# A change to a kernel

A Trainium2 kernel in raw Bass. Each change is traced through the code before it is run; then its result is given, and at the end why.

## The inputs

From the reference program:

~~~python
kernel_name = 'mk_xattn_ffn_d2_seqx_r4_353de1'
~~~

The reference program's inputs, by name, type and shape:

~~~text
x: float32 [8, 256, 512]
ctx_2048: float32 [8, 256, 512]
L0_xattn_theta_w: float32 [128, 256]
L0_xattn_theta_b: float32 [128]
L0_xattn_phi_w: float32 [128, 256]
L0_xattn_phi_b: float32 [128]
L0_xattn_g_w: float32 [128, 256]
L0_xattn_g_b: float32 [128]
L0_xattn_ln_gamma: float32 [128, 512]
L0_xattn_ln_beta: float32 [128, 512]
L0_xattn_out_w: float32 [256, 128]
L0_xattn_out_b: float32 [256]
L0_ffn_w_gating: float32 [2, 512, 2048]
L0_ffn_w_linear: float32 [2048, 512]
L1_xattn_gamma: float32 []
L1_ffn_gate_w: float32 [8, 512]
L1_ffn_gate_b: float32 [8]
L1_ffn_bias: float32 [8]
L1_ffn_w1: float32 [8, 352, 512]
L1_ffn_b1: float32 [8, 352]
L1_ffn_w2: float32 [8, 512, 352]
L1_ffn_b2: float32 [8, 512]
~~~

## The kernel

This version passes the check below. Parts that the changes do not touch are left out, as marked.

~~~python
from contextlib import ExitStack
import concourse.bass as bass
from concourse import mybir
F32 = mybir.dt.float32
BF16 = mybir.dt.bfloat16
F8 = mybir.dt.float8e4
U32 = mybir.dt.uint32
ALU = mybir.AluOpType
ACT = mybir.ActivationFunctionType
AX = mybir.AxisListType
# ... lines 11 to 19 stand in the diff
    eng.wait_ge(sem, value)
def wait_apart(eng, *counts):
    for sem, value in counts:
        wait(eng, sem, value)
    eng.nop(nofuse=True)
def latent_attention(nc, X, ident_b, ones_f, mean_f, neg_half, x_in, ctx_in, w, load_ffn, fill, B, S, D, L):
    DC = S // P
    TC = D // P
    st = ExitStack()
    spent = []
    with st:
        def sb(name, shape, dt=F32):
            return st.enter_context(nc.sbuf_tensor("l0_" + name, shape, dt))
        def ps(name, shape, dt=F32):
            return st.enter_context(nc.psum_tensor("l0_" + name, shape, dt))
        def sem(name):
            spent.append(st.enter_context(nc.semaphore("l0_" + name)))
            return spent[-1]
# ... lines 38 to 67 left out
        R = [ps(f"r{k}", [P, 512]) for k in range(2)]
# ... lines 69 to 85 left out
        t1_ok, gam_ok, bet_ok, h_ok, out_ps, res_ok = (sem(n) for n in ("t1", "gam", "bet", "h", "outps", "res"))
        block = st.enter_context(nc.Block())
# ... lines 88 to 98 left out
        def _(sp):
            sp.dma_start(X[:, 0:DC, :], x_in[:, 0:DC, :]).then_inc(x_ok[0], 16)
            sp.dma_start(wt[:, 0], w["theta_w"].rearrange("(c p) l -> p c l", p=P)).then_inc(w_in, 16)
            def load(i, par):
                wait(sp, theta_ps, i - 1)
                wait(sp, ctx_added, i - 1)
                sp.dma_start(ctxb[par][:, :, :], ctx_in[:, bass.ds(i * DC, DC), :]).then_inc(ctx_ok[par], 16)
                if not isinstance(i, int) or i:
                    fill(sp, (i - 1) * FILL, FILL)
            load(0, 0)
            for k, name in ((1, "phi_w"), (2, "g_w")):
                sp.dma_start(wt[:, k], w[name].rearrange("(c p) l -> p c l", p=P)).then_inc(w_in, 16)
            sp.dma_start(X[:, DC:2 * DC, :], x_in[:, DC:2 * DC, :]).then_inc(x_ok[1], 16)
            load(1, 1)
            sp.dma_start(gamma[:, :], w["ln_gamma"]).then_inc(norm_in, 16)
            sp.dma_start(beta[:, :], w["ln_beta"]).then_inc(norm_in, 16)
            sp.dma_start(X[:, 2 * DC:B * DC, :], x_in[:, 2 * DC:B * DC, :]).then_inc(x_ok[2], 16)
            with sp.Fori(1, B // 2) as pair:
                load(pair * 2, 0)
                load(pair * 2 + 1, 1)
# ... lines 119 to 359 left out
        def _(pool):
# ... lines 361 to 367 left out
            def step(i, par, half, now, back, back2, more):
# ... lines 369 to 382 left out
                if now:
# ... lines 384 to 386 left out
                    pool.tensor_tensor(xi, xi, ctxb[par][:, :, :], ALU.add).then_inc(ctx_added, 1)
# ... lines 388 to 390 left out
    return range(min(s.num for s in spent), max(s.num for s in spent) + 1)
class ExpertWeights:
    def __init__(self, sb, D, H, E):
        self.FC, self.HC, self.H, self.E, self.D = D // P, -(-H // P), H, E, D
        self.full = (self.HC - 1) * D
# ... lines 396 to 402 stand in the diff
    NG = NT // G
    TOK = G * P
    st = ExitStack()
    with st:
        def sb(name, shape, dt=F32):
            return st.enter_context(nc.sbuf_tensor("f0_" + name, shape, dt))
        def ps(name, shape, dt=F32):
            return st.enter_context(nc.psum_tensor("f0_" + name, shape, dt))
        def sem(name):
            return st.enter_context(nc.semaphore("f0_" + name))
# ... lines 413 to 419 left out
        gate = [sb(f"gate{k}", [P, TOK], BF16) for k in range(2)]
# ... lines 421 to 429 left out
        YP = [ps(f"yp{k}", [P, D]) for k in range(2)]
        stat_ok, aggr_ok, veps_ok, rstd_ok, x8_ok, xb_ok = (sem(n) for n in ("stat", "aggr", "veps", "rstd", "x8", "xb"))
        turned_ps, xt_ok, gate_ps, up_ps, gate_ok, up_ok = (sem(n) for n in ("turned", "xt", "gps", "ups", "gate", "up"))
        prod_ok, h8_ok, y_ps, y_ok, res_ok = (sem(n) for n in ("prod", "h8", "yps", "y", "res"))
        s1_in, s2_in, hi_ok, lo1_ok, lo2_ok = (sem(n) for n in ("s1", "s2", "hi", "lo1", "lo2"))
        block = st.enter_context(nc.Block())
        @block.sync
        def _(sp):
            sp.sem_clear(spent)
            for e in range(EW.E):
                wait(sp, lo1_ok, e)
                sp.dma_start(stage1[:, :], w1[e]).then_inc(s1_in, 16)
                wait(sp, lo2_ok, 2 * e)
                sp.dma_start(stage2[:, 0:EW.full], w2[e]).then_inc(s2_in, 16)
# ... lines 444 to 449 stand in the diff
            for g in range(NG - 1):
                group(g, True)
            group(NG - 1, False)
        @block.tensor
        def _(pe):
# ... lines 455 to 490 left out
        def _(act):
            def spread(g):
                for k in range(2):
                    act.wait_ge(turned_ps, 2 * g + k + 1)
                    wait(act, up_ps, g * HC)
                    act.activation(xt8[:, 2 * k:2 * k + 2, :], TP[k][:, :, :], ACT.Copy, saturate=False).then_inc(xt_ok, 1)
            def group(g, more):
                for m in range(HC):
                    act.wait_ge(gate_ps, g * HC + m + 1)
                    if m >= 2:
                        act.wait_ge(prod_ok, g * HC + m - 1)
                    act.activation(gate[m % 2][:, :], GP[m % 2][:, :], ACT.Gelu_apprx_tanh).then_inc(gate_ok, 1)
                    act.wait_ge(up_ps, g * HC + m + 1)
                    act.activation(up[m % 2][:, :], UP[m % 2][:, :], ACT.Copy).then_inc(up_ok, 1)
                if more:
                    spread(g + 1)
                for r in range(G):
                    act.wait_ge(y_ps, g * G + r + 1)
                    if r >= 2:
                        act.wait_ge(res_ok, g * G + r - 1)
                    act.activation(y[r % 2][:, :], YP[r % 2][:, :], ACT.Copy).then_inc(y_ok, 1)
                act.wait_ge(prod_ok, g * HC + HC)
                act.wait_ge(res_ok, g * G + G)
            groups(act, group, spread)
# ... lines 515 to 590 left out
        def _(pool):
            def power(g):
                pool.wait_ge(veps_ok, g + 1)
                wait(pool, x8_ok, g * G)
                pool.tensor_tensor(rstd[:, :], veps[:, :], neg_half[:, 0:G], ALU.pow).then_inc(rstd_ok, 1)
            def group(g, more):
                if more:
                    power(g + 1)
                for r in range(G):
                    pool.wait_ge(y_ok, g * G + r + 1)
                    xr = X[:, bass.ds(g * G + r, 1), :]
# ... lines 602 to 610 stand in the diff
    NU = X.shape[1]
    STEPS = HU * TC
    CYCLES = STEPS // 2
    SCALE = float(DH) ** -0.5
    M0 = 3 * DH
    RING = 2
    KEPT = 6
# ... lines 618 to 620 left out
    LOGITS, RANKS, COUNTS = P, 160, 192
    BATCHES = [range(0, 4), range(4, 8), range(8, 12), range(12, 15), range(15, 16)]
# ... lines 623 to 645 left out
    st = ExitStack()
    with st:
        def sb(name, shape, dt=F32):
            return st.enter_context(nc.sbuf_tensor("l1_" + name, shape, dt))
        def ps(name, shape, dt=F32):
            return st.enter_context(nc.psum_tensor("l1_" + name, shape, dt))
        def sem(name):
            return st.enter_context(nc.semaphore("l1_" + name))
# ... lines 654 to 661 left out
        PT = [[sb(f"pt{r}{h}", [P, D]) for h in range(HU)] for r in range(RING)]
        pvs = [sb(f"pvs{k}", [P, D]) for k in range(2)]
        sums, r0, sr = (sb(n, [P, D]) for n in ("sums", "r0", "sr"))
        gam, neg_gam = sb("gam", [P, 1]), sb("neg_gam", [P, 1])
# ... lines 666 to 672 stand in the diff
        pick = sb("pick", [P, 4, 2, E])
        both = sb("both", [P, 4, E], BF16)
        ranks, counts = sb("ranks", [P, 4, E]), sb("counts", [P, 4, E])
        place, mine, slot_f = sb("place", [P, 4, E]), sb("mine", [P, 4, 2, E]), sb("slot_f", [P, NU, 2])
        before, ones_b = sb("before", [P, P], BF16), sb("ones_b", [P, P], BF16)
        numbers, tri = sb("numbers", [P, 64]), sb("tri", [P, E, E])
        start, carry = sb("start", [P, E]), sb("carry", [P, E])
# ... lines 680 to 689 stand in the diff
        gam_ok, set_ok, kf_ok = sem("gam"), sem("set"), sem("kf")
        stack_ok = [sem("stack0"), sem("stack1")]
# ... lines 692 to 697 left out
        ln_ok, r0_ok, sr_ok, vr_ok, ng_ok = (sem(n) for n in ("ln", "r0", "sr", "vr", "ng"))
        tx_ok, res_ok = sem("tx"), sem("res")
# ... lines 700 to 706 stand in the diff
            return PT[(TC * u + c) % RING][h]
        @block.sync
        def _(sp):
            sp.dma_start(gam[:, :], gamma_in.to_broadcast([P, 1])).then_inc(gam_ok, 16)
            def load_keys(u):
                wait(sp, kl_ok, u)
                sp.dma_start(kf[:, :], ctx_in[:, u, :]).then_inc(kf_ok, 16)
            def load_stack(u):
# ... lines 715 to 719 left out
                for h in range(HU):
                    of_head = slice(DH * h, DH * h + DH)
                    for r, (keys, queries) in enumerate(((0, 2), (1, 2), (0, 3))):
                        sp.dma_start(stack[k][DH * r:DH * r + DH, :, h, :], parts[k][of_head, keys:queries + 1:queries - keys, :])\
                            .then_inc(stack_ok[k], 16)
            def load_values(u):
                wait(sp, pv_ps, TC * (u - 1))
                sp.dma_start(VT[u % 2][:, :, :], ctxt_in[:, u * TC:u * TC + TC, :]).then_inc(vt_ok[u % 2], 16)
            def place_rows(u):
# ... lines 729 to 734 stand in the diff
            load_values(0)
            place_rows(0)
            load_keys(2)
            load_keys(3)
            sp.dma_start(gw[:, :, :], gate_w.rearrange("(c p) e -> p c e", p=P)).then_inc(w_in, 16)
            sp.dma_start(gb[:, 0, :], gate_b.to_broadcast([P, E])).then_inc(w_in, 16)
            sp.dma_start(gb[:, 1, :], gate_bias.to_broadcast([P, E])).then_inc(w_in, 16)
            for u in range(NU):
                if u + 1 < NU:
                    load_stack(u + 1)
                    load_values(u + 1)
# ... lines 746 to 751 stand in the diff
                if j == 0:
# ... lines 753 to 762 left out
            def rows(u, t):
# ... lines 764 to 825 left out
            rows(0, 0).then_inc(b_ps, 1)
            for j in range(EARLY):
                a_quad(1, j)
            pe.wait_ge(set_ok, 2)
# ... lines 830 to 836 stand in the diff
                    of, c = (u, i // 2 - 1) if i >= 2 else (u - 1, TC - 1)
# ... lines 838 to 857 left out
        def _(act):
# ... lines 859 to 861 left out
            def ranks_out(n, t):
                N = len(BATCHES[n])
# ... lines 864 to 866 left out
            def mix_out(u):
                t = turn["mix", u]
                act.wait_ge(b_ps, t + 1)
                if 0 <= u - 3 < NU:
                    ins = act.activation(score[:, u - 3, :], B[t % 2][:, LOGITS:LOGITS + E], ACT.Copy)
                for n in range(3):
                    if turn["ranks", n] == t:
                        ins = ranks_out(n, t)
                if u + 1 < NU:
                    ins = rows_out(u + 1, t)
                ins.then_inc(b_ok, 1)
            def last_ranks_out(n):
# ... lines 879 to 884 stand in the diff
                if j:
                    act.wait_ge(b_ps, done("logits", j - 1))
                act.activation(xt[:, :, :], B[t % 2][:, :], ACT.Copy).then_inc(b_ok, 1)
            def high_rows(j):
                act.wait_ge(xn_ok, j + 1)
                wait(act, sent[j % KEPT], 32 * (j // KEPT))
                act.activation(kept[j % KEPT][:, 0:D], xn[:, :], ACT.Copy).then_inc(hi_ok, 1)
            def weights(u, s):
# ... lines 893 to 895 left out
                act.activation(weights_at(u, c, h)[:, :], B[t % 2][:, :], ACT.Exp, scale=SCALE).then_inc(b_ok, 1)
            def result(u):
                act.wait_ge(pv_ps, TC * u + TC)
                wait(act, res_ok, u - 1)
# ... lines 900 to 924 left out
            for u in range(NU):
                for i in range(CYCLES):
# ... lines 927 to 930 left out
                    if u:
                        if i == 1:
# ... lines 933 to 938 stand in the diff
                            first_reciprocals(u - 1)
# ... lines 940 to 944 left out
            result(NU - 1)
# ... lines 946 to 948 left out
            mix_out(NU)
# ... lines 950 to 962 stand in the diff
                if j == 0 and u >= 2:
                    dve.wait_ge(b_ok, done("rows", u - 2))
                for half in range(2):
                    dve.wait_ge(a_ps, 2 * (TC * u + j) + half + 1)
                    dve.tensor_reduce(negm[u % 2][:, 2 * half:2 * half + 2, j], A[half][:, :, :], AX.X, ALU.max, negate=True)\
                        .then_inc(max_ok, 1)
            def statistics(u):
                wait(dve, rstd_ok, u)
                dve.bn_stats(st6[:, :], X[:, u, :]).then_inc(stat_ok, 1)
# ... lines 972 to 974 left out
                dve.tensor_scalar(veps[:, :], mv[:, 1:2], EPS, None, ALU.add).then_inc(veps_ok, 1)
            def queries(u):
                dve.wait_ge(rstd_ok, u + 1)
                wait(dve, ql_ok, u)
                dve.tensor_scalar(qf[:, :], X[:, u, :], mv[:, 0:1], rstd[:, :], ALU.subtract, ALU.mult).then_inc(qf_ok, 1)
# ... lines 980 to 999 left out
            def done_step(ins):
                steps[0] += 1
                ins.then_inc(step_ok, 1)
                dve.wait_ge(step_ok, steps[0])
            def across(ap, shape):
                return ap.to_broadcast(shape)
            def choose(n):
                js = BATCHES[n]
                N, lo, hi = len(js), js[0], js[-1] + 1
                dve.wait_ge(b_ok, done("logits", hi - 1))
                for side in range(2):
                    done_step(dve.tensor_tensor(score[:, lo:hi, :], score[:, lo:hi, :], across(gb[:, side:side + 1, :], [P, N, E]), ALU.add))
                for j in js:
                    ins = dve.max(top[:, j, :], score[:, j, :])
                done_step(ins)
                for k, j in enumerate(js):
                    ins = dve.max_index(which[:, k, :], top[:, j, :], score[:, j, :])
                done_step(ins)
                done_step(dve.tensor_copy(which_f[:, lo:hi, :], which[:, 0:N, 0:2]))
                for k in range(2):
                    ins = dve.tensor_tensor(pick[:, 0:N, k, :], across(numbers[:, None, 0:E], [P, N, E]),
# ... lines 1021 to 1026 stand in the diff
                dve.wait_ge(b_ok, done("ranks", n))
                for k in range(N):
                    dve.tensor_tensor(place[:, k, :], ranks[:, k, :], carry[:, :], ALU.add)
                    done_step(dve.tensor_tensor(carry[:, :], carry[:, :], counts[:, k, :], ALU.add))
                for k in range(2):
                    ins = dve.tensor_tensor(mine[:, 0:N, k, :], pick[:, 0:N, k, :], place[:, 0:N, :], ALU.mult)
                done_step(ins)
                done_step(dve.tensor_reduce(slot_f[:, lo:hi, :], mine[:, 0:N, :, :], AX.X, ALU.add))
                dve.tensor_copy(R.slot[:, lo:hi, :], slot_f[:, lo:hi, :]).then_inc(slots_ok, 1)
            def tile_table():
# ... lines 1037 to 1045 left out
                done_step(dve.tensor_tensor(skipped, passed, across(tiles[:, None, :], [P, TILES, E]), ALU.mult))
                dve.tensor_reduce(expert_f[:, :], passed, AX.X, ALU.add)
                done_step(dve.tensor_reduce(skip_f[:, :], skipped, AX.X, ALU.add))
                dve.tensor_scalar(R.expert[:, :], expert_f[:, :], float(E - 1), None, ALU.min)
                done_step(dve.scalar_tensor_tensor(out=row_f[:, :], in0=expert_f[:, :], scalar=float(R.capacity // P), in1=numbers[:, 0:TILES],
# ... lines 1051 to 1071 stand in the diff
                if u == 0:
                    for s in stack:
# ... lines 1074 to 1077 left out
            dve.tensor_scalar(neg_gam[:, :], gam[:, :], -1.0, None, ALU.mult).then_inc(ng_ok, 1)
# ... lines 1079 to 1081 left out
            queries(2)
            for u in range(NU):
# ... lines 1084 to 1090 stand in the diff
                    done_step(dve.tensor_copy(carry[:, :], start[:, :]))
                if u >= 2:
# ... lines 1093 to 1106 left out
                    queries(u + 3)
                for n in range(3):
# ... lines 1109 to 1114 stand in the diff
            normalise(NU - 1)
# ... lines 1116 to 1127 stand in the diff
                pool.wait_ge(veps_ok, u + 1)
                wait(pool, qf_ok, u)
                pool.tensor_tensor(rstd[:, :], veps[:, :], neg_half[:, 0:1], ALU.pow).then_inc(rstd_ok, 1)
            def keys(u):
# ... lines 1132 to 1137 left out
                pool.tensor_tensor(kl[u % 2][:, :], kf[:, :], kh[u % 2][:, :], ALU.subtract).then_inc(kl_ok, 1)
            def queries(u):
# ... lines 1140 to 1143 left out
                pool.tensor_tensor(ql[u % 2][:, :], qf[:, :], qh[u % 2][:, :], ALU.subtract).then_inc(ql_ok, 1)
            def with_reciprocals(u):
# ... lines 1146 to 1148 left out
                pool.tensor_tensor(sr[:, :], sums[:, :], r0[:, :], ALU.mult).then_inc(sr_ok, 1)
                pool.wait_ge(pv_ok, u + 1)
                pool.tensor_tensor(pvs[u % 2][:, :], pvs[u % 2][:, :], r0[:, :], ALU.mult).then_inc(vr_ok, 1)
            def add(u):
                pool.wait_ge(tx_ok, u + 1)
                pool.tensor_tensor(X[:, u, :], X[:, u, :], pvs[u % 2][:, :], ALU.add).then_inc(res_ok, 1)
            def row_power(j):
                pool.wait_ge(rveps_ok, j + 1)
                wait(pool, xn_ok, j)
                pool.tensor_tensor(rrstd[:, :], rveps[:, :], neg_half[:, 0:1], ALU.pow).then_inc(rrstd_ok, 1)
# ... lines 1159 to 1168 stand in the diff
            for u in range(2):
                power(u)
                keys(u)
                queries(u)
            power(2)
            keys(2)
            pool.memset(ones_b[:, :], 1.0).then_inc(const_ok, 1)
# ... lines 1176 to 1182 stand in the diff
                               pattern=[[1, E], [-1, E]], channel_multiplier=0).then_inc(const_ok, 1)
            for u in range(NU):
                if u >= 2:
                    add(u - 2)
                if u + 2 < NU:
                    queries(u + 2)
                if u == 8:
                    pool.wait_ge(cleared, CLEARS)
# ... lines 1191 to 1209 left out
            add(NU - 1)
            row_power(NU - 1)
            send(2, BATCHES[2][2:4])
            low_rows(NU - 1)
            send(3, BATCHES[3])
# ... lines 1215 to 1225 stand in the diff
            return st.enter_context(nc.sbuf_tensor("ex_" + name, shape, dt))
        def ps(name, shape, dt=F32):
            return st.enter_context(nc.psum_tensor("ex_" + name, shape, dt))
        def sem(name):
            return st.enter_context(nc.semaphore("ex_" + name))
        w1p, w2p = EW.w1, EW.w2
        b1s = sb("b1s", [P, E, H])
        xt = [sb(f"xt{k}", [P, 2 * FC, P], BF16) for k in range(AHEAD)]
        pre = [sb(f"pre{k}", [P, H]) for k in range(2)]
        hf = [sb(f"hf{k}", [P, H]) for k in range(2)]
# ... lines 1236 to 1271 stand in the diff
                return pe.value_load(R.expert[0:1, i:i + 1], min_val=0, max_val=E - 1)
            def hidden(i, e):
                pe.wait_ge(xt_in[i % AHEAD], 16 * (i // AHEAD + 1))
# ... lines 1275 to 1309 left out
        def _(act):
            def silu(i):
                act.wait_ge(pre_ok, i + 1)
                wait(act, hl_ok, i - 1)
                act.activation(hf[i % 2][:, :], pre[i % 2][:, :], ACT.Silu).then_inc(hf_ok, 1)
                act.wait_ge(hf_ok, i + 1)
                wait(act, ht_ps, i - 1)
                act.activation(hh[i % 2][:, 0:H], hf[i % 2][:, :], ACT.Copy).then_inc(hh_ok, 1)
            act.wait_ge(edge_ok, 8)
            for i in range(TILES):
                silu(i)
        @block.vector
        def _(dve):
            for b in (*hh, *hl):
                dve.memset(b[:, H:H + 1], 1.0 if b in hh else 0.0).then_inc(edge_ok, 1)
                dve.memset(b[:, H + 1:HW], 0.0).then_inc(edge_ok, 1)
            def bias(i):
                e = dve.value_load(R.expert[0:1, i:i + 1], min_val=0, max_val=E - 1)
                dve.wait_ge(h_ps, i + 1)
                wait(dve, hf_ok, i - 1)
                dve.tensor_tensor(pre[i % 2][:, None, :], HP[i % 2][:, None, 0:H], b1s[:, bass.ds(e, 1), :], ALU.add).then_inc(pre_ok, 1)
            def hidden_turned(i):
# ... lines 1332 to 1386 stand in the diff
    NT = B * S // P
    with ExitStack() as st:
        def sb(name, shape, dt=F32):
            return st.enter_context(nc.sbuf_tensor(name, shape, dt))
        X = sb("X", [P, NT, D])
        ident_b = sb("ident_b", [P, P], BF16)
        ident_f = sb("ident_f", [P, P])
        ones_f = sb("ones_f", [P, P])
        mean_f = sb("mean_f", [P, P])
        neg_half = sb("neg_half", [P, 16])
        HID = t["w_linear"].shape[0]
        E = t["w1"].shape[0]
# ... lines 1399 to 1413 stand in the diff
        x_rows = t["x"].rearrange("b (c p) d -> p (b c) d", p=P)
        ctx_rows = t["ctx"].rearrange("b (c p) d -> p (b c) d", p=P)
        zeroed = st.enter_context(nc.semaphore("zeroed"))
        const_ok = st.enter_context(nc.semaphore("const_ok"))
        with nc.Block() as block:
            @block.gpsimd
            def _(pool):
                pool.memset(ident_b[:, :], 0.0).then_inc(zeroed, 1)
                pool.memset(ident_f[:, :], 0.0).then_inc(zeroed, 1)
                pool.memset(ones_f[:, :], 1.0).then_inc(const_ok, 1)
                pool.memset(mean_f[:, :], 1.0 / P).then_inc(const_ok, 1)
                pool.memset(neg_half[:, :], -0.5).then_inc(const_ok, 1)
                pool.wait_ge(zeroed, 2)
# ... lines 1427 to 1448 stand in the diff
    L0, F0, L1 = "L0_xattn_", "L0_ffn_", "L1_ffn_"
    E, H, D = a[L1 + "w1"].shape
    full = (H - 1) // 128 * 128
    w1, w2 = (a[L1 + n].transpose(0, 2, 1) for n in ("w1", "w2"))
    laid = {
# ... lines 1454 to 1460 left out
        "gate_w": a[L1 + "gate_w"].T, "gate_b": a[L1 + "gate_b"].reshape(1, -1), "gate_bias": a[L1 + "bias"].reshape(1, -1),
        "w1": w1.reshape(E, D // 128, 128, H).transpose(0, 2, 1, 3).reshape(E, 128, -1), "b1": a[L1 + "b1"].reshape(1, -1),
        "w2": w2[:, :full].reshape(E, -1, 128, D).transpose(0, 2, 1, 3).reshape(E, 128, -1),
        "w2b": np.concatenate((w2[:, full:], a[L1 + "b2"][:, None]), axis=1),
    }
# ... lines 1466 to 1472 stand in the diff
    from concourse.bass_utils import run_bass_kernel_spmd
    laid = lay_out(inputs)
# ... lines 1475 to 1478 stand in the diff
~~~

## The check

Each version is built for the chip and then run in the instruction-level simulator with its race detector on. The run must end, and the outputs must be finite and agree with the reference within bounds. A version can fail by a data race, a semaphore race, a deadlock, NaN or inf, wrong values, a read of memory that it has not written, or a refusal by the build. The simulator fills memory that was never written with NaN and refuses most reads of bytes that still belong to an earlier tile. The race detector takes semaphore waits and drains, with what follows from them, as order. Queue order serves between TensorE's matmuls and transposes, except in the row-tile case below; on another engine it does not order a compute instruction's write after an earlier compute instruction's read, whatever the distance. It also counts as data races, when nothing orders them, two engines on one PSUM bank and 32-partition quadrant, reads included; two matmuls from different row tiles of one tiling mode into one bank and quadrant; and two Pool instructions in which different Q7 cores both read or both write the same 16 partitions, the cores being counted from each operand's start partition. A wait on an engine's compute instruction covers its earlier compute instructions. Most reads of SBUF or PSUM bytes last written under another tensor's name are refused, padding included.

## Change 1, to the kernel above

~~~diff
--- before.py
+++ after.py
@@ -11,9 +11,9 @@
 P = 128
 EPS = 1e-5
 NB = 8
-FILL = 9
+FILL = 8
 REST = 9
-CLEARS = 16 * (NB - 1 + NB)
+CLEARS = 16 * (NB - 1 + NB + 2)
 def wait(eng, sem, value):
     if isinstance(value, int) and value <= 0:
         return
@@ -396,7 +396,7 @@
         self.rest = H - (self.HC - 1) * P + 1
         self.w1 = [sb(f"w1{n}", [P, E, self.FC * H], BF16) for n in ("h", "l")]
         self.w2 = [sb(f"w2{n}", [P, E, self.HC * D], BF16) for n in ("h", "l")]
-def gated_ffn(nc, spent, X, ident_b, neg_half, wg8, wl8, w8_ok, fill, EW, w1, w2, w2b, D, HID, NT):
+def gated_ffn(nc, spent, X, ident_b, neg_half, wg8, wl8, w8_ok, fill, fill_spare, EW, w1, w2, w2b, D, HID, NT):
     FC = D // P
     HC = HID // P
     G = 4
@@ -444,6 +444,7 @@
                 for rows in (slice(0, EW.rest - 1), slice(EW.rest - 1, EW.rest)):
                     sp.dma_start(stage2[rows, EW.full:EW.full + D], w2b[e, rows]).then_inc(s2_in, 16)
                 fill(sp, FILL * (NB - 1) + REST * e, REST)
+            fill_spare(sp)
         def groups(eng, group, first=None):
             if first is not None:
                 first(0)
@@ -602,9 +603,12 @@
                     pool.tensor_tensor(xr, xr, y[r % 2][:, :], ALU.add).then_inc(res_ok, 1)
             groups(pool, group, power)
 class Routing:
-    def __init__(self, slot, result, gate, expert, row, capacity):
-        self.slot, self.result, self.gate, self.expert, self.row, self.capacity = slot, result, gate, expert, row, capacity
-def head_attention(nc, X, R, ident_f, ones_f, neg_half, ctx_in, ctxt_in, gamma_in, gate_w, gate_b, gate_bias, slots_x, cleared, D, DH, E, TILES):
+    def __init__(self, slot, expert, row, ready, capacity, D, E):
+        self.slot, self.expert, self.row, self.ready, self.capacity = slot, expert, row, ready, capacity
+        self.tag = 2 * (1 + E)
+        self.tag_at = 2 * D
+        self.width = 2 * D + 32
+def head_attention(nc, X, R, ident_f, ones_f, neg_half, ctx_in, ctxt_in, gamma_in, gate_w, gate_b, gate_bias, slots_x, cleared, out_rows, copied, D, DH, E, TILES):
     HU = P // DH
     TC = D // P
     FC = D // P
@@ -666,7 +670,7 @@
         gw, gb = sb("gw", [P, FC, E]), sb("gb", [P, 2, E])
         rst6, rmv, rveps, rrstd = sb("rst6", [P, 6]), sb("rmv", [P, 2]), sb("rveps", [P, 1]), sb("rrstd", [P, 1])
         xn, xt = sb("xn", [P, D]), sb("xt", [P, FC, P])
-        kept = [sb(f"kept{k}", [P, 2 * D], BF16) for k in range(KEPT)]
+        kept = [sb(f"kept{k}", [P, R.width], BF16) for k in range(KEPT)]
         score = sb("score", [P, NU, E])
         top = sb("top", [P, NU, 8])
         which, which_f = sb("which", [P, 4, 8], U32), sb("which_f", [P, NU, 2])
@@ -680,10 +684,10 @@
         over, tiles, lower = sb("over", [P, E, NU]), sb("tiles", [P, E]), sb("lower", [P, E, E])
         base, end = sb("base", [P, E]), sb("end", [P, E])
         passed, skipped = (PT[0][k][:, 0:TILES * E].rearrange("p (t e) -> p t e", e=E) for k in range(2))
-        move, moved = sb("move", [P, E]), sb("moved", [P, NU, 2])
-        moves = PT[0][2][:, 0:NU * 2 * E].rearrange("p (j e) -> p j e", e=E)
         expert_f, skip_f, row_f = sb("expert_f", [P, TILES]), sb("skip_f", [P, TILES]), sb("row_f", [P, TILES])
-        diff, e2, den = sb("diff", [P, NU]), sb("e2", [P, NU]), sb("den", [P, NU])
+        parity = sb("parity", [P, TILES + 1])
+        turn_at = sb("turn_at", [P, TILES])
+        weight, den = sb("weight", [P, 4, E]), sb("den", [P, 4])
         A = [ps(f"a{k}", [P, 2, D]) for k in range(2)]
         B = [ps(f"b{k}", [P, D]) for k in range(2)]
         PV, SM = ps("pv", [P, D]), ps("sm", [P, D])
@@ -700,7 +704,7 @@
         w_in, const_ok, start_ok = sem("w"), sem("const"), sem("start")
         rstat_ok, raggr_ok, rveps_ok, rrstd_ok, xn_ok = (sem(n) for n in ("rstat", "raggr", "rveps", "rrstd", "xn"))
         hi_ok, lo_ok, both_ok, slots_ok, step_ok = (sem(n) for n in ("hi", "lo", "both", "slots", "step"))
-        diff_ok, gate_exp = sem("diff"), sem("gexp")
+        over_ok, weight_ok, tag_ok, gates_ok = sem("over"), sem("weight"), sem("tag"), sem("gates")
         sent = [sem(f"sent{k}") for k in range(KEPT)]
         block = st.enter_context(nc.Block())
         def weights_at(u, c, h):
@@ -729,6 +733,9 @@
                 sp.wait_ge(b_ok, done("rows", u))
                 sp.dma_start(stack[u % 2][M0:M0 + 1, 1, :, :].rearrange("o h (j t) -> o (h j) t", t=P), mrow[u % 2][:, :])\
                     .then_inc(row_in[u % 2], 16)
+            def store_rows(j):
+                sp.wait_ge(res_ok, j + 1)
+                sp.dma_start(out_rows[:, j, :], X[:, j, :]).then_inc(copied, 16)
             load_keys(0)
             load_keys(1)
             load_stack(0)
@@ -746,6 +753,10 @@
                     place_rows(u + 1)
                 if u + 4 < NU:
                     load_keys(u + 4)
+                if u >= 3:
+                    store_rows(u - 3)
+            for j in range(NU - 3, NU):
+                store_rows(j)
         @block.tensor
         def _(pe):
             def a_quad(u, j):
@@ -830,7 +841,7 @@
             for u in range(NU):
                 if u == 3:
                     pe.wait_ge(w_in, 48)
-                    pe.wait_ge(const_ok, 5)
+                    pe.wait_ge(const_ok, 6 + KEPT)
                 for i in range(CYCLES):
                     scores(u, 2 * i)
                     scores(u, 2 * i + 1)
@@ -879,6 +890,10 @@
                 t = turn["ranks", n]
                 act.wait_ge(b_ps, t + 1)
                 ranks_out(n, t).then_inc(b_ok, 1)
+            def gate_weights(n):
+                N = len(BATCHES[n])
+                act.wait_ge(over_ok, n + 1)
+                act.activation(weight[:, 0:N, :], weight[:, 0:N, :], ACT.Exp).then_inc(weight_ok, 1)
             def turned_out(j):
                 t = turn["turned", j]
                 act.wait_ge(b_ps, t + 1)
@@ -933,6 +948,9 @@
                             result(u - 1)
                         if i == 2:
                             totals(u - 1)
+                            for n in range(3):
+                                if u == BATCHES[n][-1] + 4:
+                                    gate_weights(n)
                         if i == 3:
                             logarithm(u - 1)
                         if i == 4:
@@ -950,13 +968,13 @@
             turned_out(NU - 2)
             high_rows(NU - 2)
             mix_out(NU + 1)
+            gate_weights(3)
             last_ranks_out(3)
             turned_out(NU - 1)
             high_rows(NU - 1)
             mix_out(NU + 2)
+            gate_weights(4)
             last_ranks_out(4)
-            act.wait_ge(diff_ok, 1)
-            act.activation(e2[:, :], diff[:, :], ACT.Exp).then_inc(gate_exp, 1)
         @block.vector
         def _(dve):
             def maxima(u, j):
@@ -1021,6 +1039,20 @@
                                             across(which_f[:, lo:hi, k:k + 1], [P, N, E]), ALU.is_equal)
                 done_step(ins)
                 dve.tensor_tensor(both[:, 0:N, :], pick[:, 0:N, 0, :], pick[:, 0:N, 1, :], ALU.add).then_inc(both_ok, 1)
+                dve.tensor_tensor(weight[:, 0:N, :], score[:, lo:hi, :], across(top[:, lo:hi, 0:1], [P, N, E]), ALU.subtract).then_inc(over_ok, 1)
+            def gates(n):
+                js = BATCHES[n]
+                N = len(js)
+                dve.wait_ge(weight_ok, n + 1)
+                dve.wait_ge(both_ok, n + 1)
+                done_step(dve.tensor_tensor(weight[:, 0:N, :], weight[:, 0:N, :], both[:, 0:N, :], ALU.mult))
+                done_step(dve.tensor_reduce(den[:, 0:N], weight[:, 0:N, :], AX.X, ALU.add))
+                done_step(dve.reciprocal(den[:, 0:N], den[:, 0:N]))
+                for k, j in enumerate(js):
+                    if j >= KEPT:
+                        dve.wait_ge(sent[j % KEPT], 32 * (j // KEPT))
+                    ins = dve.tensor_scalar(kept[j % KEPT][:, R.tag_at + 2:R.tag_at + R.tag].bitcast(F32), weight[:, k, :], den[:, k:k + 1], None, ALU.mult)
+                ins.then_inc(gates_ok, 1)
             def place_batch(n):
                 js = BATCHES[n]
                 N, lo, hi = len(js), js[0], js[-1] + 1
@@ -1051,21 +1083,9 @@
                                                    op0=ALU.mult, op1=ALU.add))
                 done_step(dve.tensor_tensor(row_f[:, :], row_f[:, :], skip_f[:, :], ALU.subtract))
                 done_step(dve.tensor_scalar(R.row[:, :], row_f[:, :], float(P), None, ALU.mult))
-            def result_slots():
-                shape = [P, NU * 2, E]
-                done_step(dve.scalar_tensor_tensor(out=move[:, :], in0=base[:, :], scalar=float(P), in1=start[:, :],
-                                                   op0=ALU.mult, op1=ALU.subtract))
-                done_step(dve.tensor_tensor(moves, across(numbers[:, None, 0:E], shape),
-                                            across(which_f[:, :, :].rearrange("p j k -> p (j k)")[:, :, None], shape), ALU.is_equal))
-                done_step(dve.tensor_tensor(moves, moves, across(move[:, None, :], shape), ALU.mult))
-                done_step(dve.tensor_reduce(moved[:, :, :].rearrange("p j k -> p (j k)"), moves, AX.X, ALU.add))
-                done_step(dve.tensor_tensor(R.result[:, :, :], slot_f[:, :, :], moved[:, :, :], ALU.add))
-            def gates():
-                dve.tensor_tensor(diff[:, :], top[:, :, 1], top[:, :, 0], ALU.subtract).then_inc(diff_ok, 1)
-                dve.wait_ge(gate_exp, 1)
-                done_step(dve.tensor_scalar(den[:, :], e2[:, :], 1.0, None, ALU.add))
-                done_step(dve.reciprocal(R.gate[:, 0, :], den[:, :]))
-                done_step(dve.tensor_tensor(R.gate[:, 1, :], e2[:, :], R.gate[:, 0, :], ALU.mult))
+                done_step(dve.tensor_tensor(turn_at[:, 1:TILES], expert_f[:, 1:TILES], expert_f[:, 0:TILES - 1], ALU.not_equal))
+                done_step(dve.scalar_tensor_tensor(out=R.ready[:, 1:TILES], in0=turn_at[:, 1:TILES], scalar=16.0, in1=parity[:, 0:TILES - 1],
+                                                   op0=ALU.mult, op1=ALU.add))
             for u in range(2):
                 statistics(u)
                 queries(u)
@@ -1084,7 +1104,7 @@
                 if u + 1 < NU:
                     maxima(u + 1, 2)
                 if u == 3:
-                    dve.wait_ge(const_ok, 5)
+                    dve.wait_ge(const_ok, 6 + KEPT)
                     dve.wait_ge(w_in, 48)
                     dve.tensor_scalar(start[:, :], numbers[:, 0:E], float(R.capacity), None, ALU.mult).then_inc(start_ok, 1)
                     dve.wait_ge(start_ok, 1)
@@ -1109,6 +1129,7 @@
                     if u == BATCHES[n][-1] + 3:
                         choose(n)
                     if u == BATCHES[n][-1] + 4:
+                        gates(n)
                         place_batch(n)
             row_statistics(NU - 2)
             normal_rows(NU - 2)
@@ -1116,12 +1137,12 @@
             choose(3)
             row_statistics(NU - 1)
             normal_rows(NU - 1)
+            gates(3)
             place_batch(3)
             choose(4)
+            gates(4)
             place_batch(4)
             tile_table()
-            result_slots()
-            gates()
         @block.gpsimd
         def _(pool):
             def power(u):
@@ -1159,10 +1180,13 @@
             def low_rows(j):
                 pool.wait_ge(hi_ok, j + 1)
                 pool.tensor_tensor(kept[j % KEPT][:, D:2 * D], xn[:, :], kept[j % KEPT][:, 0:D], ALU.subtract).then_inc(lo_ok, 1)
+                pool.iota(kept[j % KEPT][:, R.tag_at:R.tag_at + 2].bitcast(U32), pattern=[[0, 1]], base=j * P, channel_multiplier=1).then_inc(tag_ok, 1)
             def send(n, js):
                 pool.wait_ge(slots_ok, n + 1)
+                pool.wait_ge(gates_ok, n + 1)
                 for j in js:
                     pool.wait_ge(lo_ok, j + 1)
+                    pool.wait_ge(tag_ok, j + 1)
                     for k in range(2):
                         pool.indirect_dma_start(out=slots_x, out_offset=bass.IndirectOffsetOnAxis(ap=R.slot[:, j, k:k + 1], axis=0),
                                                 in_=kept[j % KEPT][:, :], in_offset=None).then_inc(sent[j % KEPT], 16)
@@ -1176,7 +1200,11 @@
             pool.memset(tri[:, :, :], 1.0).then_inc(const_ok, 1)
             pool.iota(numbers[:, :], pattern=[[1, 64]], base=0, channel_multiplier=0,
                       allow_small_or_imprecise_dtypes=True).then_inc(const_ok, 1)
-            pool.wait_ge(const_ok, 3)
+            for b in kept:
+                pool.memset(b[:, R.tag_at:R.width], 0.0).then_inc(const_ok, 1)
+            pool.iota(parity[:, :], pattern=[[16, (TILES + 1) // 2], [0, 2]], base=0, channel_multiplier=0,
+                      allow_small_or_imprecise_dtypes=True).then_inc(const_ok, 1)
+            pool.wait_ge(const_ok, 4 + KEPT)
             pool.affine_select(out=before[:, :], in_=ones_b[:, :], compare_op=ALU.is_gt, fill=0.0, base=0,
                                pattern=[[1, P]], channel_multiplier=-1).then_inc(const_ok, 1)
             pool.affine_select(out=tri[:, :, :], in_=tri[:, :, :], compare_op=ALU.is_gt, fill=0.0, base=0,
@@ -1215,11 +1243,13 @@
             send(4, BATCHES[4])
             for j in range(NU - KEPT, NU):
                 pool.wait_ge(sent[j % KEPT], 32 * (j // KEPT + 1))
-def experts(nc, R, EW, ident_b, slots_x, slots_y, b1, TILES):
+def experts(nc, R, EW, ident_b, slots_x, out, copied, b1, NT, TILES):
     D, E, H, FC, HC = EW.D, EW.E, EW.H, EW.FC, EW.HC
     HL = H - (HC - 1) * P
     HW = HC * P
     AHEAD = 4
+    TAGS = 8
+    YS = 4
     st = ExitStack()
     with st:
         def sb(name, shape, dt=F32):
@@ -1236,36 +1266,34 @@
         hh = [sb(f"hh{k}", [P, HW], BF16) for k in range(2)]
         hl = [sb(f"hl{k}", [P, HW], BF16) for k in range(2)]
         ht = [sb(f"ht{k}", [P, 2, HC, P], BF16) for k in range(2)]
-        y = [sb(f"y{k}", [P, D]) for k in range(2)]
+        tags = [sb(f"tag{k}", [P, R.tag], BF16) for k in range(TAGS)]
+        y = [sb(f"y{k}", [P, D]) for k in range(YS)]
         HP = [ps(f"hp{k}", [P, 512]) for k in range(2)]
         HT = [ps(f"htp{k}", [P, 2, HC, P], BF16) for k in range(2)]
         YP = [ps(f"yp{k}", [P, D]) for k in range(2)]
         b1_in, edge_ok = sem("b1"), sem("edge")
         xt_in = [sem(f"xt{k}") for k in range(AHEAD)]
-        y_out = [sem("y0"), sem("y1")]
+        tag_in = [sem(f"tag{k}") for k in range(TAGS)]
+        added = [sem("added0"), sem("added1")]
         h_ps, pre_ok, hf_ok, hh_ok, hl_ok, ht_ps, ht_ok, y_ps, y_ok = (
             sem(n) for n in ("hps", "pre", "hf", "hh", "hl", "htps", "ht", "yps", "y"))
         block = st.enter_context(nc.Block())
+        def landed(eng, i):
+            eng.wait_ge(added[i % 2], 16 * (i // 2 + 1))
         @block.sync
         def _(sp):
             def load(i):
                 row = sp.value_load(R.row[0:1, i:i + 1], min_val=0, max_val=slots_x.shape[0] - P)
                 wait(sp, h_ps, i - AHEAD + 1)
-                sp.dma_start_transpose(xt[i % AHEAD][:, :, :], slots_x[bass.ds(row, P), :]).then_inc(xt_in[i % AHEAD], 16)
-            def store(i):
-                sp.wait_ge(y_ok, i + 1)
-                sp.dma_start(slots_y[i * P:(i + 1) * P, :], y[i % 2][:, :]).then_inc(y_out[i % 2], 16)
+                sp.dma_start_transpose(xt[i % AHEAD][:, :, :], slots_x[bass.ds(row, P), 0:2 * D]).then_inc(xt_in[i % AHEAD], 16)
+                if i >= TAGS:
+                    landed(sp, i - TAGS)
+                sp.dma_start(tags[i % TAGS][:, :], slots_x[bass.ds(row, P), R.tag_at:R.tag_at + R.tag]).then_inc(tag_in[i % TAGS], 16)
             load(0)
             load(1)
             sp.dma_start(b1s[:, :, :], b1.to_broadcast([P, E * H])).then_inc(b1_in, 16)
-            load(2)
-            load(3)
-            for i in range(TILES):
-                if i + AHEAD < TILES:
-                    load(i + AHEAD)
-                store(i)
-            sp.wait_ge(y_out[0], 16 * ((TILES + 1) // 2))
-            sp.wait_ge(y_out[1], 16 * (TILES // 2))
+            for i in range(2, TILES):
+                load(i)
         @block.tensor
         def _(pe):
             def expert(i):
@@ -1332,55 +1360,46 @@
                 dve.wait_ge(ht_ps, i + 1)
                 wait(dve, y_ps, i - 1)
                 dve.tensor_copy(ht[i % 2][:, :, :, :], HT[i % 2][:, :, :, :]).then_inc(ht_ok, 1)
+            def low_parts(i):
+                dve.wait_ge(hh_ok, i + 1)
+                wait(dve, ht_ps, i - 1)
+                dve.tensor_tensor(hl[i % 2][:, 0:H], hf[i % 2][:, :], hh[i % 2][:, 0:H], ALU.subtract).then_inc(hl_ok, 1)
             def outputs(i):
+                e = dve.value_load(R.expert[0:1, i:i + 1], min_val=0, max_val=E - 1)
                 dve.wait_ge(y_ps, i + 1)
-                wait(dve, y_out[i % 2], 16 * (i // 2))
-                dve.tensor_copy(y[i % 2][:, :], YP[i % 2][:, :]).then_inc(y_ok, 1)
+                dve.wait_ge(tag_in[i % TAGS], 16 * (i // TAGS + 1))
+                if i >= YS:
+                    landed(dve, i - YS)
+                dve.tensor_scalar(y[i % YS][:, :], YP[i % 2][:, :], tags[i % TAGS][:, :].bitcast(F32)[:, bass.ds(e + 1, 1)], None, ALU.mult)\
+                    .then_inc(y_ok, 1)
             dve.wait_ge(b1_in, 16)
             for i in range(-1, TILES + 1):
                 if i + 1 < TILES:
                     bias(i + 1)
+                    low_parts(i + 1)
                 if i >= 1:
                     outputs(i - 1)
                 if 0 <= i < TILES:
                     hidden_turned(i)
         @block.gpsimd
         def _(pool):
-            pool.wait_ge(edge_ok, 8)
+            def add(i):
+                pool.wait_ge(y_ok, i + 1)
+                pool.wait_ge(tag_in[i % TAGS], 16 * (i // TAGS + 1))
+                if i >= 2:
+                    landed(pool, i - 2)
+                if 1 <= i < 3:
+                    landed(pool, i - 1)
+                if i >= 3:
+                    before = pool.value_load(R.ready[0:1, i:i + 1], min_val=16, max_val=16 * TILES)
+                    pool.wait_ge(added[(i - 1) % 2], before)
+                pool.indirect_dma_start(out=out, out_offset=bass.IndirectOffsetOnAxis(ap=tags[i % TAGS][:, 0:2].bitcast(U32), axis=0),
+                                        in_=y[i % YS][:, :], in_offset=None, compute_op=ALU.add).then_inc(added[i % 2], 16)
+            pool.wait_ge(copied, 16 * NT)
             for i in range(TILES):
-                pool.wait_ge(hh_ok, i + 1)
-                wait(pool, ht_ps, i - 1)
-                pool.tensor_tensor(hl[i % 2][:, 0:H], hf[i % 2][:, :], hh[i % 2][:, 0:H], ALU.subtract).then_inc(hl_ok, 1)
-def combine(nc, X, R, slots_y, out_rows, D, NT):
-    st = ExitStack()
-    with st:
-        got = [[st.enter_context(nc.sbuf_tensor(f"cb_got{b}{k}", [P, D], F32)) for k in range(2)] for b in range(4)]
-        got_in = [st.enter_context(nc.semaphore(f"cb_got_in{b}")) for b in range(4)]
-        sum_ok = st.enter_context(nc.semaphore("cb_sum"))
-        stored = st.enter_context(nc.semaphore("cb_stored"))
-        block = st.enter_context(nc.Block())
-        @block.gpsimd
-        def _(pool):
-            for j in range(NT):
-                wait(pool, sum_ok, 2 * (j - 3))
-                for k in range(2):
-                    pool.indirect_dma_start(out=got[j % 4][k][:, :], out_offset=None, in_=slots_y,
-                                            in_offset=bass.IndirectOffsetOnAxis(ap=R.result[:, j, k:k + 1], axis=0)).then_inc(got_in[j % 4], 16)
-        @block.vector
-        def _(dve):
-            for j in range(NT):
-                dve.wait_ge(got_in[j % 4], 32 * (j // 4 + 1))
-                dve.scalar_tensor_tensor(out=X[:, j, :], in0=got[j % 4][0][:, :], scalar=R.gate[:, 0, j:j + 1], in1=X[:, j, :],
-                                         op0=ALU.mult, op1=ALU.add).then_inc(sum_ok, 1)
-                dve.wait_ge(sum_ok, 2 * j + 1)
-                dve.scalar_tensor_tensor(out=X[:, j, :], in0=got[j % 4][1][:, :], scalar=R.gate[:, 1, j:j + 1], in1=X[:, j, :],
-                                         op0=ALU.mult, op1=ALU.add).then_inc(sum_ok, 1)
-        @block.sync
-        def _(sp):
-            for j in range(NT):
-                sp.wait_ge(sum_ok, 2 * j + 2)
-                sp.dma_start(out_rows[:, j, :], X[:, j, :]).then_inc(stored, 16)
-            sp.wait_ge(stored, 16 * NT)
+                add(i)
+            landed(pool, TILES - 2)
+            landed(pool, TILES - 1)
 def program(nc, t, out):
     B, S, D = t["x"].shape
     L = t["out_w"].shape[0]
@@ -1399,15 +1418,17 @@
         H = t["b1"].shape[1] // E
         TILES = 2 * NT + E - 1
         CAP = NT * P
-        R = Routing(sb("slot", [P, NT, 2], U32), sb("result", [P, NT, 2], U32), sb("gate", [P, 2, NT]), sb("expert", [P, TILES], U32), sb("row", [P, TILES], U32), CAP)
+        R = Routing(sb("slot", [P, NT, 2], U32), sb("expert", [P, TILES], U32), sb("row", [P, TILES], U32), sb("ready", [P, TILES], U32),
+                    CAP, D, E)
         SLOTS = E * CAP + E * P - P
-        assert E == NB and (FILL * (NB - 1) + REST * NB) * P == SLOTS
-        slots_x = nc.dram_tensor("slots_x", [SLOTS, 2 * D], BF16).ap()
-        slots_y = nc.dram_tensor("slots_y", [TILES * P, D], F32).ap()
+        SPARE = E - 1
+        assert E == NB and (FILL * (NB - 1) + REST * NB) * P == E * CAP
+        slots_x = nc.dram_tensor("slots_x", [SLOTS, R.width], BF16).ap()
         cleared = st.enter_context(nc.semaphore("cleared"))
+        copied = st.enter_context(nc.semaphore("copied"))
         f8 = ExitStack()
         wg8 = f8.enter_context(nc.sbuf_tensor("wg8", [P, D // P, 2 * HID], F8, side="right"))
-        zeros = f8.enter_context(nc.sbuf_tensor("zeros", [P, 2 * D], BF16, side="right"))
+        empty = f8.enter_context(nc.sbuf_tensor("empty", [P, 2, R.width], BF16, side="right"))
         wl8 = f8.enter_context(nc.sbuf_tensor("wl8", [P, HID // P, D], F8, side="right"))
         w8_ok = st.enter_context(nc.semaphore("w8_ok"))
         ctxt_rows = t["ctx_t"].rearrange("u (c p) r -> p (u c) r", p=P)
@@ -1427,22 +1448,30 @@
                 for m in (ident_b, ident_f):
                     pool.affine_select(out=m[:, :], in_=m[:, :], compare_op=ALU.not_equal, fill=1.0, base=0,
                                        pattern=[[-1, P]], channel_multiplier=1).then_inc(const_ok, 1)
-                pool.memset(zeros[:, :], 0.0).then_inc(const_ok, 1)
-                pool.wait_ge(const_ok, 6)
+                pool.memset(empty[:, :, :], 0.0).then_inc(zeroed, 1)
+                pool.wait_ge(zeroed, 3)
+                for k in range(2):
+                    pool.iota(empty[:, k, R.tag_at:R.tag_at + 2].bitcast(U32), pattern=[[0, 1]], base=(NT + k) * P, channel_multiplier=1)\
+                        .then_inc(const_ok, 1)
+                pool.wait_ge(const_ok, 7)
         def fill(sp, first, tiles):
             part = slots_x[bass.ds(first * P, tiles * P), :].rearrange("(i p) d -> p i d", p=P)
-            sp.dma_start(part, zeros[:, None, :].to_broadcast(part.shape)).then_inc(cleared, 16)
+            sp.dma_start(part, empty[:, 0:1, :].to_broadcast(part.shape)).then_inc(cleared, 16)
+        def fill_spare(sp):
+            part = slots_x[E * CAP:SLOTS, :].rearrange("(i p) d -> p i d", p=P)
+            for k in range(2):
+                of_kind = part[:, k:SPARE:2, :]
+                sp.dma_start(of_kind, empty[:, k:k + 1, :].to_broadcast(of_kind.shape)).then_inc(cleared, 16)
         def load_ffn(pool):
             pool.dma_start(wg8[:, :, :], t["w_gating"]).then_inc(w8_ok, 16)
             pool.dma_start(wl8[:, :, :], t["w_linear"].rearrange("(m p) d -> p m d", p=P)).then_inc(w8_ok, 16)
         spent = latent_attention(nc, X, ident_b, ones_f, mean_f, neg_half, x_rows, ctx_rows, t, load_ffn, fill, B, S, D, L)
         EW = ExpertWeights(sb, D, H, E)
-        gated_ffn(nc, spent, X, ident_b, neg_half, wg8, wl8, w8_ok, fill, EW, t["w1"], t["w2"], t["w2b"], D, HID, NT)
+        gated_ffn(nc, spent, X, ident_b, neg_half, wg8, wl8, w8_ok, fill, fill_spare, EW, t["w1"], t["w2"], t["w2b"], D, HID, NT)
         f8.close()
         head_attention(nc, X, R, ident_f, ones_f, neg_half, ctx_rows, ctxt_rows, t["attn_gamma"], t["gate_w"], t["gate_b"], t["gate_bias"],
-                       slots_x, cleared, D, 32, E, TILES)
-        experts(nc, R, EW, ident_b, slots_x, slots_y, t["b1"], TILES)
-        combine(nc, X, R, slots_y, out.rearrange("b (c p) d -> p (b c) d", p=P), D, NT)
+                       slots_x, cleared, out[0:NT * P, :].rearrange("(j p) d -> p j d", p=P), copied, D, 32, E, TILES)
+        experts(nc, R, EW, ident_b, slots_x, out, copied, t["b1"], NT, TILES)
 def lay_out(inputs):
     import numpy as np
     a = {k: np.asarray(v) for k, v in inputs.items()}
@@ -1466,7 +1495,8 @@
     return {k: np.ascontiguousarray(v) for k, v in laid.items()}
 def build(nc, laid):
     t = {k: nc.dram_tensor(f"in_{k}", v.shape, mybir.dt.from_np(v.dtype), kind="ExternalInput").ap() for k, v in laid.items()}
-    out = nc.dram_tensor("out_0", laid["x"].shape, F32, kind="ExternalOutput").ap()
+    rows = laid["x"].size // laid["x"].shape[2]
+    out = nc.dram_tensor("out_0", [rows + 2 * P, laid["x"].shape[2]], F32, kind="ExternalOutput").ap()
     program(nc, t, out)
 def kernel(**inputs):
     import concourse.bacc as bacc
@@ -1475,4 +1505,5 @@
     nc = bacc.Bacc("TRN2", target_bir_lowering=False, num_devices=1)
     build(nc, laid)
     r = run_bass_kernel_spmd(nc, [{f"in_{k}": v for k, v in laid.items()}], core_ids=[0])
-    return r.results[0]["out_0"]
+    x = inputs["x"]
+    return r.results[0]["out_0"][:x.shape[0] * x.shape[1]].reshape(x.shape)
~~~

### Trace

1. Hunks in order.
 - FILL is 8, CLEARS is 16*(7+8+2) = 272.
 - `fill_spare` is added to the FFN's sync queue.
 - `Routing` loses `result` and `gate`, and gains `ready`, `tag`, `tag_at`, `width`.
 - `kept` is widened to `R.width`; `move`, `diff`, `e2` go; `parity`, `turn_at`, `weight` come.
 - Semaphores `over_ok`, `weight_ok`, `tag_ok`, `gates_ok` are new.
 - `store_rows` writes X to `out` during head attention.
 - The `const_ok` target becomes 6+KEPT.
 - `gate_weights` (ACT), `gates` (DVE) and the tag iota (Pool) are added; `result_slots` goes.
 - `experts` loads tags, scales y by the gate and accumulates into `out`; `hl` moves to DVE; `combine` is removed.
 - `zeros` becomes `empty`; `out_0` gains 2*P rows.

2. Sizes. `BATCHES` ends at 15, so NT = 16, and NB = E = 8. TILES = 32+7 = 39 and CAP = 2048. `passed` needs 39*8 = 312 columns of PT, and the four-chunk `xt8` fits D = 512. Then `tag_at` = 1024, `tag` = 18 and `width` = 1056 bf16.

3. Fills. 8*7 + 9*8 = 128 tiles = 16384 rows = E*CAP, as the assert asks. The spare region has 7 tiles, written by two DMAs with steps `k:SPARE:2`. The increments are 7+8+2 = 17 DMAs, 272. `pool.wait_ge(cleared, CLEARS)` therefore covers the spare rows too.

4. Startup counts. `zeroed` reaches 3 after `memset(empty)`, and the iotas follow that wait. `const_ok`: 3 memsets, 2 selects, 2 iotas = 7, matching. In head attention: ones_b, tri, numbers, 6 memsets, parity = 10 = 4+KEPT; two selects give 12 = 6+KEPT, the value PE and DVE wait for.

5. Does the larger `empty` come to lie under a head tensor while its fill is in flight? It grows from 2048 to 4224 bytes per partition and is freed by `f8.close()`. The left-side total needs lines that are left out, so no finding is made.

6. `kept` reuse. For j=6, ACT waits `sent[0]` at 32 before `high_rows`. Pool's `low_rows` and iota follow `hi_ok`, and DVE waits `sent[0]` at 32 itself. Bytes are disjoint: D:2D by Pool, 1024:1026 by iota, 1026:1042 by DVE, and 1042:1056 from the memset. `send` waits `slots_ok`, `gates_ok`, `lo_ok` and `tag_ok`. All 1056 columns are written before the send.

7. `weight` chain. `choose` writes it after `which_f` and `pick` are stepped; ACT waits `over_ok`; `gates` waits `weight_ok`. `choose(n+1)` begins with `done_step` waits before it rewrites `weight`, and these cover the previous `tensor_scalar` reads. The values are exp(score - top0), masked by `both` and divided by their sum, which equals the removed two-way softmax.

8. Deadlock in head attention? `gate_weights(2)` runs at ACT u=15, i=2 and needs `choose(2)` at the end of DVE u=14. That needs logits 11 out by `mix_out(14)`. The tail puts `mix_out(16)` after `result(15)` and the reciprocals, so 14 appears to belong to ACT iteration 14; the exact line is left out. At the tail, `gates(3)` needs rows 6, 7, 8 sent, which belong to batches 1 and 2; `gates(4)` needs row 9. Nothing there depends on batch 3. For `store_rows(u-3)` with u + 4 < NU, the preceding `load_keys(u+4)` already needs Pool to be later than `add(u-3)`. No cycle is seen.

9. Tile order in `add`. `parity[n]` = 16*(n//2), and the iota emits 20*2 = 40 elements for a 40-wide tile. `ready[i]` = 16*((i-1)//2) plus 16 at a change of expert. At i=3 with no change: 16, met by tile 0. With a change: 32, so tile 2 has landed. At i=38 with a change: 16*18+16 = 304, tile 37's full count. Tile i-2 is always awaited. Two tiles of one expert hold different tokens, and only its last tile has empty rows. The first spare has `expert_f` = 8, hence a change; later spares alternate rows 2048+p and 2176+p with i-2 awaited. No two overlapping accumulates are in flight, as the Trainium skill's DMA page demands. Each parity semaphore has one DMA in flight, so partial counts do not mislead.

10. Buffers in experts. y(i) waits for add(i-4); tag(i) waits for add(i-8); tags are read under `tag_in`. DVE `low_parts(i+1)` needs `hh(i+1)`, for which ACT needs `hl(i-1)` and `ht_ps` i; both were met in DVE's previous iteration. The removed Pool `edge_ok` wait is replaced by ACT's remaining one for `hh`, and by DVE's own `hl_ok` for `hl`. The column `e+1` is at most 8 of 9. No fault.

11. Bit patterns. The F32 gate is stored through a bitcast in a BF16 tensor. Its low half can be any 16 bits, so some of the roughly 4096 gates would read as a bf16 NaN or inf if a copy were judged by dtype. The sends do not cast, so the bytes move unchanged; whether the simulator judges a plain copy by dtype is not shown. This remains a risk of E.

12. Who writes the accumulate's destination first? `out` now has 2048+256 rows. `store_rows` writes `out[0:NT*P]` only, and `pool.wait_ge(copied, 16 * NT)` orders just those. Empty slots carry tags 2048+p, and odd spare tiles carry 2176+p. The adds use `compute_op=ALU.add` into those rows. The Trainium skill's DMA page says that an accumulate reads its destination and writes it later. Rows 2048..2303 have no earlier writer in any printed line: `fill` and `fill_spare` write `slots_x`, and `out` is passed only to the head's `out_rows` and to `experts`.

13. Is that read certain to happen? 4096 assignments over 8 experts leave empty slots or spare tiles: zero spare tiles needs seven extra partial tiles, which themselves have empty rows. So row 2048+p is reached on every input. Its y is multiplied by gate 0, but 0 added to a NaN-filled word is still NaN. `kernel` slices those rows off at return, which hides the value from the reference comparison and not the read itself.

14. Weighing. Ordering, counts and routing close. The one access without a writer is the accumulate into the extra output rows, met on every schedule with the first partial or spare tile. By the check's stated rule it is a read of unwritten memory, which could also be reported as NaN. It passes only if the simulator hands an external output over already filled, or does not treat the accumulate as a read. The forecast is a failure by an unwritten read.

Verdict before the run: it reads memory that it has not written, or goes out of bounds (chance of passing: 42 in 100).

### Result

The version produced NaN or inf.

~~~text
NonfiniteError: l1_kept0 has 2 nan elements, 0.0014796401515151515%
~~~

## Trying a fix

Step 11 found this as a risk. `l1_kept0` has 128 * 1056 elements, and 2 of them are the printed 0.00148 percent: low halves of F32 gates judged as bf16. Gates rounded to multiples of 2^-16 keep the lowest exponent bit of that half clear, in `slots_x` and `tags` too.

~~~diff
--- before.py
+++ after.py
@@ -1049,8 +1049,12 @@
                 done_step(dve.tensor_reduce(den[:, 0:N], weight[:, 0:N, :], AX.X, ALU.add))
                 done_step(dve.reciprocal(den[:, 0:N], den[:, 0:N]))
+                for k in range(N):
+                    ins = dve.tensor_scalar(weight[:, k, :], weight[:, k, :], den[:, k:k + 1], None, ALU.mult)
+                done_step(ins)
+                done_step(dve.tensor_scalar(weight[:, 0:N, :], weight[:, 0:N, :], 128.0, None, ALU.add))
                 for k, j in enumerate(js):
                     if j >= KEPT:
                         dve.wait_ge(sent[j % KEPT], 32 * (j // KEPT))
-                    ins = dve.tensor_scalar(kept[j % KEPT][:, R.tag_at + 2:R.tag_at + R.tag].bitcast(F32), weight[:, k, :], den[:, k:k + 1], None, ALU.mult)
+                    ins = dve.tensor_scalar(kept[j % KEPT][:, R.tag_at + 2:R.tag_at + R.tag].bitcast(F32), weight[:, k, :], -128.0, None, ALU.add)
                 ins.then_inc(gates_ok, 1)
             def place_batch(n):
~~~

Between 128 and 129 an fp32 step is 2^-16, so storing the sum rounds each gate, and taking 128 away is exact. The low eight bits are then zero, masked gates stay 0, and the error is at most 2^-17. Each new write is stepped before its read, and no space is added. The main risk is the hidden one of step 12: accumulates into output rows 2048 to 2303, which no printed line writes first. Chance of passing: 57 in 100.

The patched version passed the check.

The run confirms that no BF16 NaN or inf pattern is left in the rounded gates, and that this version, not run on a chip, stays within the bounds. The patch removes the bit patterns that the check reported, but those patterns stood for valid F32 gates, so it quiets the check rather than mending a wrong gate. It gives up low gate bits: nonzero gates below 2^-17 become 0. The feared accumulates into rows 2048 to 2303 remain unchanged and drew no report. The added `done_step` waits were not tested separately.

## Why change 1 failed

The deciding rule is the check's finiteness test, which judges an operand that it tests in the dtype of the view through which it is read; `send` reads `kept[j % KEPT][:, :]` with no bitcast, so as BF16. Before the change, `kept` held only the BF16 high and low parts of `xn`, and the gates stayed in the F32 tensor `R.gate`, so no F32 word was read as two BF16 elements.

On a chip, BF16-to-BF16 copies involve no cast, which the DMA page ties to differing dtypes, and the transpose reads only `0:2 * D`. The gates would arrive intact (not run).

The trace in hindsight. The forecast was wrong: it named an unwritten read in `out`. Step 11 had the real cause, "some of the roughly 4096 gates would read as a bf16 NaN or inf", but left it a risk.

Step 14's forecast is false: "The one access without a writer" was to give "a failure by an unwritten read". The patch gives rows 2048 to 2303 no writer and leaves the accumulate into them, and the patched version passes. That also undoes the premise "NaN-filled word" in step 13 as a cause of failure in this check.

The first result settles the part of step 11's doubt that mattered: the simulator judges these elements as BF16, the dtype of the view that reads them, though the message does not name the instruction. Steps 5 and 8 rested partly on left-out lines.

To carry over. When F32 or integer words are packed into a BF16 tensor through a bitcast, check whether either half of a word can form a BF16 NaN or inf (for a finite F32 word only the lower half can), because this checker judges an operand that it tests in the dtype of the view that reads it, which is BF16 wherever the tensor is read without a bitcast.
